# A change to a kernel

A Trainium2 kernel in raw Bass for eight cores. Each change is traced through the code before it is run; then its result is given, and at the end why.

## The inputs

From the reference program:

~~~python
kernel_name = 'mk_prb_d1_jaxref_1024_a4d800'
def setup_inputs(seed: int = 0):
    np.random.seed(seed)
    _w = jnp.asarray
    def _L0_attn_setup():
        import jax, jax.numpy as jnp
        import numpy as np
        B, S, H = (2, 8192, 1024)
        NUM_HEADS = 16
        HEAD_DIM = H // NUM_HEADS
        KERNEL = 7
        DILATION = 1
        SCALE = 1.0 / np.sqrt(HEAD_DIM)
        key = jax.random.key(seed)
        ks = jax.random.split(key, 9)
        init = 0.02
        return {'hidden_states': jax.random.normal(ks[0], (B, S, H), dtype=jnp.float32), 'w_q': jax.random.normal(ks[1], (H, H), dtype=jnp.float32) * init, 'b_q': jnp.zeros((H,), dtype=jnp.float32), 'w_k': jax.random.normal(ks[2], (H, H), dtype=jnp.float32) * init, 'b_k': jnp.zeros((H,), dtype=jnp.float32), 'w_v': jax.random.normal(ks[3], (H, H), dtype=jnp.float32) * init, 'b_v': jnp.zeros((H,), dtype=jnp.float32), 'w_o': jax.random.normal(ks[4], (H, H), dtype=jnp.float32) * init, 'b_o': jnp.zeros((H,), dtype=jnp.float32)}
    _L0_attn_in = _L0_attn_setup()
    def _L0_ffn_setup():
        import jax, jax.numpy as jnp
        import numpy as np
        EPS = 1e-05
        @jax.custom_vjp
        def ste_quantize(w):
            scale = jnp.maximum(jnp.mean(jnp.abs(w)), EPS)
            return jnp.clip(jnp.round(w / scale), -1.0, 1.0)
        def _ste_fwd(w):
            return (ste_quantize(w), None)
        def _ste_bwd(_, g):
            return (g,)
        ste_quantize.defvjp(_ste_fwd, _ste_bwd)
        key = jax.random.key(seed)
        k1, k2 = jax.random.split(key)
        x = jax.random.normal(k1, (8, 8192, 1024), dtype=jnp.float32)
        weight = jax.random.normal(k2, (1024, 1024), dtype=jnp.float32) * 0.02
        return {'x': x, 'weight': weight}
    _L0_ffn_in = _L0_ffn_setup()
    _d = {
        "L0_attn_hidden_states": _L0_attn_in["hidden_states"],
        "L0_attn_w_q": _L0_attn_in["w_q"],
        "L0_attn_b_q": _L0_attn_in["b_q"],
        "L0_attn_w_k": _L0_attn_in["w_k"],
        "L0_attn_b_k": _L0_attn_in["b_k"],
        "L0_attn_w_v": _L0_attn_in["w_v"],
        "L0_attn_b_v": _L0_attn_in["b_v"],
        "L0_attn_w_o": _L0_attn_in["w_o"],
        "L0_attn_b_o": _L0_attn_in["b_o"],
        "L0_ffn_weight": _L0_ffn_in["weight"],
    }
    _x0 = _d["L0_attn_hidden_states"]
    _d["L0_attn_hidden_states"] = jax.random.normal(jax.random.fold_in(jax.random.key(seed), 1), (2, 16384, 1024), dtype=_x0.dtype)
    del _x0
    return _d
~~~

## The kernel

This version passes the check below.

~~~python
import contextlib
import ml_dtypes
import numpy as np
import concourse.bass as bass
import concourse.mybir as mybir
from concourse.bass_utils import run_bass_kernel_spmd
F32 = mybir.dt.float32
BF16 = mybir.dt.bfloat16
AF = mybir.ActivationFunctionType
ALU = mybir.AluOpType
AX = mybir.AxisListType
H = 1024
NH = 16
NC = 8
OWN = 4096
TQ = 122
KW = 128
NW = 34
BW = 4
NB = (NW + BW - 1) // BW
ROWS = TQ * (NW - 1) + KW + 3
NEG = -1.0e30
def nwin(b):
    return min(BW, NW - BW * b)
def own_rows(i):
    return min(TQ, OWN - TQ * i)
class Queues:
    def __init__(self):
        self.items = {e: [] for e in ("sync", "gpsimd", "tensor", "vector", "scalar")}
        self.count = {}
        self.point = {}
        self.seen = {e: {} for e in self.items}
    def do(self, eng, f, key=None):
        sem = None
        if key is not None:
            sem = eng
            self.count[sem] = self.count.get(sem, 0) + 1
            self.point[key] = (sem, self.count[sem])
        self.items[eng].append((f, sem, 1))
    def dma(self, eng, slot, f, key):
        self.count[slot] = self.count.get(slot, 0) + 16
        self.point[key] = (slot, self.count[slot])
        self.items[eng].append((f, slot, 16))
    def need(self, eng, *keys):
        for key in keys:
            sem, value = self.point[key]
            if self.seen[eng].get(sem, 0) < value:
                self.seen[eng][sem] = value
                self.items[eng].append((None, sem, value))
def build_program():
    nc = bass.Bass("TRN2", target_bir_lowering=False)
    x_h = nc.dram_tensor("x", [ROWS, H], F32, kind="ExternalInput").ap()
    w_h = {n: nc.dram_tensor(n, [H, H], F32, kind="ExternalInput").ap()
           for n in ("wq", "wk", "wv", "wo", "wft")}
    bias_h = nc.dram_tensor("bias", [128, 24], F32, kind="ExternalInput").ap()
    bo_h = nc.dram_tensor("bo", [128, H], F32, kind="ExternalInput").ap()
    id_h = nc.dram_tensor("idm", [128, 128], BF16, kind="ExternalInput").ap()
    mk_h = nc.dram_tensor("mk", [128, 3 * KW], F32, kind="ExternalInput").ap()
    out_h = nc.dram_tensor("out", [OWN, H], F32, kind="ExternalOutput").ap()
    q = Queues()
    NX, NR = 3, 4
    slots = (["cm", "cb", "ci", "bo", "wq", "wk", "wv", "wo"] + [f"x{k}" for k in range(NX)] + [f"r{k}" for k in range(NR)]
             + [f"o{k}" for k in range(NR)] + [f"tx{k}" for k in range(2)] + [f"te{k}" for k in range(2)]
             + [f"f{k}" for k in range(8)])
    with contextlib.ExitStack() as st:
        def sb(name, cols, dt):
            return st.enter_context(nc.sbuf_tensor(name, [128, cols], dt))
        def ps(name, cols=1024, dt=F32):
            return st.enter_context(nc.psum_tensor(name, [128, cols], dt))
        w_b = {n: sb(n + "_b", 8 * H, BF16) for n in ("wq", "wk", "wv", "wo", "wft")}
        xnt = [sb(f"xnt{k}", 8 * BW * KW, BF16) for k in range(3)]
        qt = [sb(f"qt{k}", 8 * BW * TQ, BF16) for k in range(2)]
        kt = [sb(f"kt{k}", 8 * BW * KW, BF16) for k in range(2)]
        v_sb = [sb(f"v{k}", H, BF16) for k in range(2)]
        x_sb = [sb(f"x{k}", H, F32) for k in range(NX)]
        xn = [sb(f"xn{k}", H, BF16) for k in range(2)]
        sm = [sb(f"sm{k}", 8 * KW, F32) for k in range(2)]
        en = [sb(f"en{k}", 8 * KW, BF16) for k in range(2)]
        et2 = sb("et", 2 * H, BF16)
        et = [et2[:, H * k:H * k + H] for k in range(2)]
        wst = sb("wst", H, F32)
        idm = sb("idm_sb", 128, BF16)
        att = [sb(f"att{k}", 8 * TQ, BF16) for k in range(2)]
        xr = [sb(f"xr{k}", H, F32) for k in range(NR)]
        brow = sb("brow", H, F32)
        mk = sb("mk_sb", 3 * KW, F32)
        bias = sb("bias_sb", 24, F32)
        bq8 = sb("bq8", 8, F32)
        bvb = sb("bvb", 8 * 128, BF16)
        ones = sb("ones", 128, F32)
        cst = sb("cst", 4, F32)
        bst = [sb(f"bst{k}", 12, F32) for k in range(2)]
        mv = [sb(f"mv{k}", 4, F32) for k in range(2)]
        nmx = [sb(f"nmx{k}", 8, F32) for k in range(2)]
        den = [sb(f"den{k}", 8, F32) for k in range(2)]
        rec = [sb(f"rec{k}", 8, F32) for k in range(2)]
        wab = sb("wab", 16, F32)
        p_p, p_s, p_f = ps("p_p"), ps("p_s"), ps("p_f")
        p_a, p_t = ps("p_a", 512), ps("p_t", 1024, BF16)
        wf32 = ([xr[k][:, :] for k in range(NR)]
                + [xnt[2][:, 2 * H * k:2 * H * k + 2 * H].bitcast(F32) for k in range(2)]
                + [et2[:, :].bitcast(F32), wst[:, :]])
        sems = {n: st.enter_context(nc.semaphore("s_" + n))
                for n in ["sync", "gpsimd", "tensor", "vector", "scalar"] + slots}
        block = st.enter_context(nc.Block())
        def xw(b, c, w, lo, hi):
            return xnt[b % 3][:, w * H + c * KW + lo:w * H + c * KW + hi]
        def block_cols(b, k):
            return xnt[b % 3][:, :].rearrange("p (w c n) -> p w c n", w=BW, c=8, n=KW)[:, :, k, :]
        def weight_load(n):
            for k in range(4):
                q.dma("gpsimd", n, lambda e, k=k: e.dma_start(
                    w_b[n][:, 2 * k * H:(2 * k + 2) * H].rearrange("p (c n) -> p c n", c=2, n=H),
                    w_h[n][256 * k:256 * k + 256, :].rearrange("(c p) n -> p c n", c=2, p=128)),
                    ("w", n))
        def constant_load():
            q.dma("sync", "cb", lambda e: e.dma_start(bias[:, :], bias_h[:, :]), "bias")
            q.dma("sync", "cm", lambda e: e.dma_start(mk[:, :], mk_h[:, :]), "mk")
        def consts():
            q.do("vector", lambda e: e.memset(ones[:, :], 1.0))
            q.do("vector", lambda e: e.memset(cst[:, 0:1], 1e-5))
            for k in range(2):
                q.do("vector", lambda e, k=k: e.memset(en[k][:, :], 0.0), "en0")
            q.do("vector", lambda e: e.memset(cst[:, 1:2], -0.5), "cst")
        def bias_forms():
            q.need("vector", "bias")
            q.do("vector", lambda e: e.tensor_scalar_mul(bq8[:, :], bias[:, 0:8], 0.125), "bq8")
            q.do("vector", lambda e: e.tensor_copy(
                bvb[:, :].rearrange("p (c n) -> p c n", c=8, n=128),
                bias[:, 16:24][:, :, None].broadcast_to([128, 8, 128])), "bvb")
        def x_load(i):
            if i >= NX:
                q.need("sync", ("xn", i - NX))
            q.dma("sync", f"x{i % NX}", lambda e: e.dma_start(
                x_sb[i % NX][:, :], x_h[TQ * i:TQ * i + KW, :]), ("x", i))
        def layer_norm(i):
            b, w = divmod(i, BW)
            xs, bs, m, xo = x_sb[i % NX], bst[i % 2], mv[i % 2], xn[i % 2]
            q.need("vector", ("x", i), "cst")
            for k in range(2):
                q.do("vector", lambda e, k=k: e.bn_stats(
                    bs[:, 6 * k:6 * k + 6], xs[:, 512 * k:512 * k + 512]), ("bst", i, k))
            q.need("vector", ("bst", i, 1))
            if i >= 2:
                q.need("vector", ("xn", i - 2))
            q.do("vector", lambda e: e.bn_aggr(m[:, 0:2], bs[:, 0:12]), ("mv", i))
            q.need("scalar", ("mv", i))
            q.do("scalar", lambda e: e.activation(
                m[:, 2:3], m[:, 1:2], AF.Ln, bias=cst[:, 0:1]), ("ln", i))
            q.need("scalar", ("ln", i))
            q.do("scalar", lambda e: e.activation(
                m[:, 3:4], m[:, 2:3], AF.Exp, scale=cst[:, 1:2]), ("rstd", i))
        def normalise(i):
            b, w = divmod(i, BW)
            xs, m, xo = x_sb[i % NX], mv[i % 2], xn[i % 2]
            q.need("vector", ("rstd", i))
            if i >= 2:
                q.need("vector", ("txn" if i < 2 * BW + 2 else "xnt", i - 2))
            if i in (2 * BW, 2 * BW + 1):
                q.need("vector", "wft")
            q.do("vector", lambda e: e.tensor_scalar(
                xo[:, :], xs[:, :], m[:, 0:1], m[:, 3:4], ALU.subtract, ALU.mult), ("xn", i))
        def xnt_free(eng, i):
            if 2 * BW <= i < 3 * BW:
                q.need(eng, "wft")
            if i >= 3 * BW:
                q.need(eng, ("f", i - 3 * BW), ("v", i - 3 * BW), ("qk", i // BW - 3))
        def xnt_to(i):
            b, w = divmod(i, BW)
            return xnt[b % 3][:, w * H:w * H + H].rearrange("p (c n) -> p c n", c=8, n=KW)
        def xn_by_dma(i):
            q.need("sync", ("xn", i))
            xnt_free("sync", i)
            q.dma("sync", f"tx{i % 2}", lambda e: e.dma_start_transpose(xnt_to(i), xn[i % 2][:, :]),
                  ("xnt", i))
        def xn_by_pe(i):
            q.need("tensor", ("xn", i), "idm")
            if t_last:
                q.need("tensor", t_last[-1])
            for c in range(8):
                q.do("tensor", lambda e, c=c: e.transpose(
                    p_t[:, KW * c:KW * c + KW], xn[i % 2][:, 128 * c:128 * c + 128], idm[:, :]),
                    ("txn", i) if c == 7 else None)
            q.need("scalar", ("txn", i))
            q.do("scalar", lambda e: e.copy(
                xnt_to(i), p_t[:, :].rearrange("p (c n) -> p c n", c=8, n=KW)), ("xnt", i))
            t_last.append(("xnt", i))
        t_last = []
        jobs = [0]
        def next_bank():
            n = jobs[0]
            jobs[0] += 1
            if n >= 2:
                q.need("tensor", ("pev", n - 2))
            return n, p_p[:, 512 * (n % 2):512 * (n % 2) + 512]
        def q_job(b, c):
            n, bank = next_bank()
            nw = nwin(b)
            q.need("tensor", ("w", "wq"), *[("xnt", BW * b + w) for w in range(nw)])
            for k in range(8):
                q.do("tensor", lambda e, k=k: e.matmul(
                    bank[:, 0:TQ * nw],
                    w_b["wq"][:, k * H + 128 * c:k * H + 128 * c + 128],
                    block_cols(b, k)[:, 0:nw, 3:3 + TQ],
                    start=(k == 0), stop=(k == 7)), ("pj", n) if k == 7 else None)
            q.need("scalar", ("pj", n), "bq8")
            if b >= 2:
                q.need("scalar", ("s", BW * (b - 2) + BW - 1, 1))
            q.do("scalar", lambda e: e.activation(
                qt[b % 2][:, c * BW * TQ:c * BW * TQ + TQ * nw], bank[:, 0:TQ * nw], AF.Identity,
                bias=bq8[:, c:c + 1], scale=0.125), ("pev", n))
            q.point[("q", b, c)] = q.point[("pev", n)]
        def k_job(b, c):
            n, bank = next_bank()
            nw = nwin(b)
            q.need("tensor", ("w", "wk"), *[("xnt", BW * b + w) for w in range(nw)])
            for k in range(8):
                q.do("tensor", lambda e, k=k: e.matmul(
                    bank[:, 0:KW * nw],
                    w_b["wk"][:, k * H + 128 * c:k * H + 128 * c + 128],
                    block_cols(b, k)[:, 0:nw, :],
                    start=(k == 0), stop=(k == 7)), ("pj", n) if k == 7 else None)
            q.point[("qk", b)] = q.point[("pj", n)]
            q.need("vector", ("pj", n), "bias")
            if b >= 2:
                q.need("vector", ("s", BW * (b - 2) + BW - 1, 1))
            q.do("vector", lambda e: e.tensor_scalar(
                kt[b % 2][:, c * BW * KW:c * BW * KW + KW * nw], bank[:, 0:KW * nw],
                bias[:, 8 + c:9 + c], None, ALU.add), ("pev", n))
            q.point[("k", b, c)] = q.point[("pev", n)]
        def qk_part(b, part):
            for c in (2 * part, 2 * part + 1):
                q_job(b, c)
                k_job(b, c)
        v_open = {}
        def v_job(i, jh):
            b, w = divmod(i, BW)
            n, bank = next_bank()
            q.need("tensor", ("w", "wv"), ("xnt", i))
            for k in range(8):
                q.do("tensor", lambda e, k=k: e.matmul(
                    bank, xw(b, k, w, 0, KW),
                    w_b["wv"][:, k * H + 512 * jh:k * H + 512 * jh + 512],
                    start=(k == 0), stop=(k == 7)), ("pj", n) if k == 7 else None)
            if jh == 1:
                q.point[("v", i)] = q.point[("pj", n)]
            v_open[(i, jh)] = (n, bank)
        def v_evict(i, jh):
            n, bank = v_open.pop((i, jh))
            q.need("scalar", ("pj", n))
            if i >= 2:
                q.need("scalar", ("av", i - 2, 1))
            q.do("scalar", lambda e: e.copy(v_sb[i % 2][:, 512 * jh:512 * jh + 512], bank), ("pev", n))
            q.point[("vsb", i, jh)] = q.point[("pev", n)]
        def scores(i, hf):
            b, w = divmod(i, BW)
            for c in range(4 * hf, 4 * hf + 4):
                q.need("tensor", ("q", b, c), ("k", b, c))
            if i >= 1 or hf:
                q.need("tensor", ("sadd", i, 0) if hf else ("sadd", i - 1, 1))
            for c in range(4 * hf, 4 * hf + 4):
                for par in range(2):
                    col = 512 * par + KW * (c % 4)
                    rows = slice(64 * par, 64 * par + 64)
                    q.do("tensor", lambda e, c=c, col=col, rows=rows: e.matmul(
                        p_s[0:TQ, col:col + KW],
                        qt[b % 2][rows, c * BW * TQ + w * TQ:c * BW * TQ + w * TQ + TQ],
                        kt[b % 2][rows, c * BW * KW + w * KW:c * BW * KW + w * KW + KW],
                        start=True, stop=True),
                        ("s", i, hf) if (c % 4 == 3 and par == 1) else None)
        def heads(t, n=TQ):
            return t[0:n, :].rearrange("p (h n) -> p h n", h=8, n=KW)
        def mask_max(i, hf):
            mt = 0 if i == 0 else (2 if i == NW - 1 else 1)
            q.need("vector", ("s", i, hf), "mk")
            if i >= 1:
                q.need("vector", ("en", i - 1, hf))
            q.do("vector", lambda e: e.tensor_tensor(
                heads(sm[hf]), heads(p_s),
                mk[0:TQ, KW * mt:KW * mt + KW][:, None, :].broadcast_to([TQ, 8, KW]),
                ALU.add), ("sadd", i, hf))
            q.need("vector", ("sadd", i, hf))
            if i >= 1:
                q.need("vector", ("exp", i - 1, hf))
            q.do("vector", lambda e: e.tensor_reduce(
                nmx[hf][0:TQ, :], heads(sm[hf]), AX.X, ALU.max, negate=True), ("nmx", i, hf))
        def exps(i, hf, of=range(8)):
            q.need("scalar", ("nmx", i, hf))
            if i >= 1:
                q.need("scalar", ("rec", i - 1, hf))
            for h in of:
                q.do("scalar", lambda e, h=h: e.activation(
                    sm[hf][0:TQ, KW * h:KW * h + KW], sm[hf][0:TQ, KW * h:KW * h + KW], AF.Exp,
                    bias=nmx[hf][0:TQ, h:h + 1], accum_out=den[hf][0:TQ, h:h + 1]),
                    ("exp", i, hf) if h == 7 else None)
        def weights(i, hf):
            q.need("vector", ("exp", i, hf))
            q.do("vector", lambda e: e.reciprocal(rec[hf][0:TQ, :], den[hf][0:TQ, :]), ("rec", i, hf))
            q.need("vector", ("rec", i, hf))
            if i >= 1:
                q.need("vector", ("et", i - 1, hf))
            else:
                q.need("vector", "en0")
            q.do("vector", lambda e: e.tensor_tensor(
                heads(en[hf]), heads(sm[hf]),
                rec[hf][0:TQ, :][:, :, None].broadcast_to([TQ, 8, KW]), ALU.mult), ("en", i, hf))
        def e_transpose(i, hf):
            q.need("sync", ("en", i, hf), ("av", i - 1, hf) if i >= 1 else "wft")
            q.dma("sync", f"te{hf}", lambda e: e.dma_start_transpose(
                et[hf].rearrange("p (h n) -> p h n", h=8, n=KW), en[hf][:, :]), ("et", i, hf))
        def att_v(i, hf):
            q.need("tensor", ("et", i, hf), ("vsb", i, hf))
            if i >= 1 or hf:
                q.need("tensor", ("att", i, 0) if hf else ("att", i - 1, 1))
            for c in range(4):
                for par in range(2):
                    col, h = TQ * c, 4 * par + c
                    q.do("tensor", lambda e, c=4 * hf + c, par=par, col=col, h=h: e.matmul(
                        p_a[64 * par:64 * par + 64, col:col + TQ],
                        v_sb[i % 2][:, 128 * c + 64 * par:128 * c + 64 * par + 64],
                        et[hf][:, KW * h:KW * h + TQ],
                        start=True, stop=True), ("av", i, hf) if (c == 3 and par == 1) else None)
        def att_evict(i, hf):
            q.need("scalar", ("av", i, hf))
            if i >= 2:
                q.need("scalar", ("o", i - 2))
            q.do("scalar", lambda e: e.copy(
                att[i % 2][:, 4 * TQ * hf:4 * TQ * hf + 4 * TQ], p_a[:, 0:4 * TQ]), ("att", i, hf))
        def f_proj(i):
            b, w = divmod(i, BW)
            q.need("tensor", "wft")
            if i >= 1:
                q.need("tensor", ("out", i - 1))
            else:
                q.need("tensor", "brow")
            for k in range(8):
                for jh in range(2):
                    q.do("tensor", lambda e, k=k, jh=jh: e.matmul(
                        p_f[0:TQ, 512 * jh:512 * jh + 512], xw(b, k, w, 3, 3 + TQ),
                        w_b["wft"][:, k * H + 512 * jh:k * H + 512 * jh + 512],
                        start=(k == 0), stop=False), ("f", i) if (k == 7 and jh == 1) else None)
        def o_proj(i):
            q.need("tensor", ("w", "wo"), ("att", i, 0))
            for k in range(8):
                if k == 4:
                    q.need("tensor", ("att", i, 1))
                for jh in range(2):
                    q.do("tensor", lambda e, k=k, jh=jh: e.matmul(
                        p_f[0:TQ, 512 * jh:512 * jh + 512], att[i % 2][:, k * TQ:k * TQ + TQ],
                        w_b["wo"][:, k * H + 512 * jh:k * H + 512 * jh + 512],
                        start=False, stop=(k == 7)), ("o", i) if (k == 7 and jh == 1) else None)
        def xr_load(i):
            if i >= NR:
                q.need("sync", ("st", i - NR))
            else:
                q.need("sync", "wft")
            q.dma("sync", f"r{i % NR}", lambda e: e.dma_start(
                xr[i % NR][:, :], x_h[3 + TQ * i:3 + TQ * i + KW, :]), ("xr", i))
        def xr_bias(i):
            n = own_rows(i)
            q.need("gpsimd", ("xr", i), "brow")
            q.do("gpsimd", lambda e: e.tensor_tensor(
                xr[i % NR][0:n, :], xr[i % NR][0:n, :], brow[0:n, :], ALU.add), ("xrb", i))
        def out_add(i):
            n = own_rows(i)
            q.need("vector", ("o", i), ("xrb", i))
            q.do("vector", lambda e: e.tensor_tensor(
                xr[i % NR][0:n, :], p_f[0:n, :], xr[i % NR][0:n, :], ALU.add), ("out", i))
        def store(i):
            n = own_rows(i)
            q.need("sync", ("out", i))
            m = n // 16 * 16
            for lo, hi in ((0, m), (m, n)):
                q.dma("sync", f"o{i % NR}", lambda e, lo=lo, hi=hi: e.dma_start(
                    out_h[TQ * i + lo:TQ * i + hi, :], xr[i % NR][lo:hi, :]), ("st", i))
        def wf_load(k):
            q.need("sync", ("w", "wk"))
            q.dma("sync", f"f{k}", lambda e: e.dma_start(
                wf32[k], w_h["wft"][128 * k:128 * k + 128, :]), ("wf", k))
        def wf_abs(k):
            q.need("scalar", ("wf", k))
            q.do("scalar", lambda e: e.activation(
                w_b["wft"][:, k * H:(k + 1) * H], wf32[k], AF.Abs, accum_out=wab[:, k:k + 1]), ("wabs", k))
        def wf_scale():
            q.need("vector", ("wabs", 7))
            q.do("vector", lambda e: e.tensor_reduce(
                wab[:, 8:9], wab[:, 0:8], AX.X, ALU.add), "wsum")
            q.need("tensor", "wsum")
            q.do("tensor", lambda e: e.matmul(
                p_f[:, 0:1], ones[:, :], wab[:, 8:9], start=True, stop=True), "wtot")
            q.need("vector", "wtot")
            q.do("vector", lambda e: e.tensor_scalar(
                wab[:, 9:10], p_f[:, 0:1], 1.0 / (H * H), 1e-5, ALU.mult, ALU.max), "wscale")
            q.need("vector", "wscale")
            q.do("vector", lambda e: e.tensor_scalar_mul(wab[:, 10:11], wab[:, 9:10], 0.5))
            q.do("vector", lambda e: e.tensor_scalar_mul(wab[:, 11:12], wab[:, 9:10], -0.5), "wthr")
        def wf_tern(j, k):
            up, dn = w_b["wft"][:, k * H:(k + 1) * H], xn[j % 2]
            q.need("vector", "wthr", ("txn", 2 * BW - 1))
            if j >= 2:
                q.need("vector", ("tern", j - 2))
            q.do("vector", lambda e: e.tensor_scalar(
                up, wf32[k], wab[:, 10:11], wab[:, 9:10], ALU.is_gt, ALU.mult))
            q.do("vector", lambda e: e.tensor_scalar(
                dn[:, :], wf32[k], wab[:, 11:12], wab[:, 9:10], ALU.is_lt, ALU.mult), ("wdn", k))
            q.need("vector", ("wdn", k))
            q.do("vector", lambda e: e.tensor_tensor(up, up, dn[:, :], ALU.subtract), ("tern", j))
            q.point["wft"] = q.point[("tern", j)]
        def bias_row():
            q.need("tensor", ("w", "wo"), "bvb", "wthr")
            for k in range(8):
                for jh in range(2):
                    q.do("tensor", lambda e, k=k, jh=jh: e.matmul(
                        p_f[:, 512 * jh:512 * jh + 512], bvb[:, 128 * k:128 * k + 128],
                        w_b["wo"][:, k * H + 512 * jh:k * H + 512 * jh + 512],
                        start=(k == 0), stop=(k == 7)), "bvwo" if (k == 7 and jh == 1) else None)
            q.need("vector", "bvwo", "bo")
            q.do("vector", lambda e: e.tensor_tensor(
                brow[:, :], p_f[:, :], brow[:, :], ALU.add), "brow")
        AHEAD = 2 * BW
        def block_load(i):
            if i < NW:
                x_load(i)
        def load_norm(i):
            layer_norm(i)
            if i >= 1:
                normalise(i - 1)
                block_load(i - 1 + NX)
        x_load(0)
        q.dma("sync", "ci", lambda e: e.dma_start(idm[:, :], id_h[:, :]), "idm")
        x_load(1)
        constant_load()
        x_load(2)
        weight_load("wq")
        weight_load("wk")
        consts()
        load_norm(0)
        load_norm(1)
        xn_by_pe(0)
        load_norm(2)
        xn_by_pe(1)
        load_norm(3)
        xn_by_pe(2)
        bias_forms()
        load_norm(4)
        xn_by_pe(3)
        for c in range(8):
            q_job(0, c)
            if c in (0, 2, 4):
                load_norm(5 + c // 2)
            if c == 5:
                normalise(7)
                block_load(7 + NX)
            if c in (2, 4, 6):
                xn_by_pe(3 + c // 2)
        for k in range(8):
            wf_load(k)
        q.need("gpsimd", ("wf", 3))
        weight_load("wv")
        weight_load("wo")
        q.dma("sync", "bo", lambda e: e.dma_start(brow[:, :], bo_h[:, :]), "bo")
        k_job(0, 0)
        xn_by_pe(7)
        for c in range(1, 8):
            k_job(0, c)
        for k in range(8):
            wf_abs(k)
        qk_part(1, 0)
        scores(0, 0)
        mask_max(0, 0)
        exps(0, 0)
        wf_scale()
        terns = list(enumerate((6, 4, 5, 0, 1, 2, 3, 7)))
        qk_part(1, 1)
        scores(0, 1)
        for j, k in terns[:2]:
            wf_tern(j, k)
        mask_max(0, 1)
        exps(0, 1)
        weights(0, 0)
        qk_part(1, 2)
        for j, k in terns[2:4]:
            wf_tern(j, k)
        weights(0, 1)
        v_job(0, 0)
        v_job(0, 1)
        v_evict(0, 0)
        v_evict(0, 1)
        qk_part(1, 3)
        for j, k in terns[4:]:
            wf_tern(j, k)
        bias_row()
        e_transpose(0, 0)
        e_transpose(0, 1)
        xr_load(0)
        xr_load(1)
        xr_bias(0)
        for s in range(NW):
            b, w = divmod(s, BW)
            n = s + 1
            ahead = [i for i in ((AHEAD, AHEAD + 1) if s == 0 else (s + AHEAD + 1,)) if i < NW]
            qk = b >= 1 and b + 1 < NB
            if s + 2 < NW:
                xr_load(s + 2)
            if n < NW:
                xr_bias(n)
            if s >= 1:
                out_add(s - 1)
                store(s - 1)
            for i in ahead:
                layer_norm(i)
            if qk:
                q_job(b + 1, 2 * w)
                k_job(b + 1, 2 * w)
            if qk:
                q_job(b + 1, 2 * w + 1)
                k_job(b + 1, 2 * w + 1)
            if n < NW:
                scores(n, 0)
                mask_max(n, 0)
                v_job(n, 0)
                v_evict(n, 0)
                exps(n, 0)
            for i in ahead:
                normalise(i)
                xn_by_dma(i)
                block_load(i + NX)
            if n < NW:
                v_job(n, 1)
                v_evict(n, 1)
                scores(n, 1)
                mask_max(n, 1)
                weights(n, 0)
            att_v(s, 0)
            if n < NW:
                e_transpose(n, 0)
            att_evict(s, 0)
            f_proj(s)
            if n < NW:
                exps(n, 1, range(4))
            att_v(s, 1)
            att_evict(s, 1)
            if n < NW:
                exps(n, 1, range(4, 8))
                weights(n, 1)
                e_transpose(n, 1)
            o_proj(s)
        out_add(NW - 1)
        store(NW - 1)
        for i in range(NW - NR, NW):
            q.need("sync", ("st", i))
        def run(e, items):
            for f, sem, n in items:
                if f is None:
                    e.wait_ge(sems[sem], n)
                elif sem is None:
                    f(e)
                else:
                    f(e).then_inc(sems[sem], n)
        @block.sync
        def _(e):
            run(e, q.items["sync"])
        @block.gpsimd
        def _(e):
            run(e, q.items["gpsimd"])
        @block.tensor
        def _(e):
            run(e, q.items["tensor"])
        @block.vector
        def _(e):
            run(e, q.items["vector"])
        @block.scalar
        def _(e):
            run(e, q.items["scalar"])
    return nc
def make_masks(core):
    t = np.arange(128)[:, None]
    j = np.arange(KW)[None, :]
    band = (j >= t) & (j <= t + 6)
    m = np.stack([band, band, band])
    half = NC // 2
    if core % half == 0:
        m[0][:, :3] = False
    if core % half == half - 1:
        m[2][:, OWN + 3 - TQ * (NW - 1):] = False
    add = np.where(m, np.float32(0.0), np.float32(NEG)).astype(np.float32)
    return np.ascontiguousarray(add.transpose(1, 0, 2).reshape(128, 3 * KW))
def kernel(L0_attn_hidden_states, L0_attn_w_q, L0_attn_b_q, L0_attn_w_k, L0_attn_b_k,
           L0_attn_w_v, L0_attn_b_v, L0_attn_w_o, L0_attn_b_o, L0_ffn_weight):
    x = np.ascontiguousarray(np.asarray(L0_attn_hidden_states, dtype=np.float32).reshape(-1, H))
    n_tok = x.shape[0]
    assert n_tok == NC * OWN
    xp = np.concatenate([np.zeros((3, H), np.float32), x,
                         np.zeros((ROWS - OWN - 3, H), np.float32)], axis=0)
    def vec(b):
        return np.asarray(b, np.float32).reshape(8, 128).T
    shared = {
        "wq": np.ascontiguousarray(L0_attn_w_q, dtype=np.float32),
        "wk": np.ascontiguousarray(L0_attn_w_k, dtype=np.float32),
        "wv": np.ascontiguousarray(L0_attn_w_v, dtype=np.float32),
        "wo": np.ascontiguousarray(L0_attn_w_o, dtype=np.float32),
        "wft": np.ascontiguousarray(np.asarray(L0_ffn_weight, np.float32).T),
        "bias": np.ascontiguousarray(np.concatenate(
            [vec(L0_attn_b_q), vec(L0_attn_b_k), vec(L0_attn_b_v)], axis=1)),
        "bo": np.ascontiguousarray(np.broadcast_to(
            np.asarray(L0_attn_b_o, np.float32).reshape(1, H), (128, H))),
    }
    nc = build_program()
    in_maps = []
    for c in range(NC):
        in_maps.append({**shared, "idm": np.eye(128).astype(ml_dtypes.bfloat16), "x": np.ascontiguousarray(xp[c * OWN:c * OWN + ROWS]),
                        "mk": make_masks(c)})
    res = run_bass_kernel_spmd(nc, in_maps, core_ids=list(range(NC)))
    out = np.concatenate([r["out"] for r in res.results], axis=0)
    return out.reshape(2, n_tok // 2, H).astype(np.float32)
~~~

## The check

Each version is built for the chip and then run in the instruction-level simulator with its race detector on. The run must end, and the outputs must be finite and agree with the reference within bounds. A version can fail by a data race, a semaphore race, a deadlock, NaN or inf, wrong values, a read of memory that it has not written, or a refusal by the build. The simulator fills memory that was never written with NaN and refuses most reads of bytes that still belong to an earlier tile.

## Change 1, to the kernel above

~~~diff
--- before.py
+++ after.py
@@ -58,8 +58,8 @@
     mk_h = nc.dram_tensor("mk", [128, 3 * KW], F32, kind="ExternalInput").ap()
     out_h = nc.dram_tensor("out", [OWN, H], F32, kind="ExternalOutput").ap()
     q = Queues()
-    NX, NR = 3, 4
-    slots = (["cm", "cb", "ci", "bo", "wq", "wk", "wv", "wo"] + [f"x{k}" for k in range(NX)] + [f"r{k}" for k in range(NR)]
+    NX, NR, NP = 3, 4, 3
+    slots = (["cm", "cb", "ci", "bo"] + [f"{n}{k}" for n in ("wq", "wk", "wv", "wo") for k in range(2)] + [f"x{k}" for k in range(NX)] + [f"r{k}" for k in range(NR)]
              + [f"o{k}" for k in range(NR)] + [f"tx{k}" for k in range(2)] + [f"te{k}" for k in range(2)]
              + [f"f{k}" for k in range(8)])
     with contextlib.ExitStack() as st:
@@ -95,8 +95,9 @@
         den = [sb(f"den{k}", 8, F32) for k in range(2)]
         rec = [sb(f"rec{k}", 8, F32) for k in range(2)]
         wab = sb("wab", 16, F32)
-        p_p, p_s, p_f = ps("p_p"), ps("p_s"), ps("p_f")
-        p_a, p_t = ps("p_a", 512), ps("p_t", 1024, BF16)
+        p_p, p_s, p_f = ps("p_p", 512 * NP), ps("p_s"), ps("p_f")
+        p_a = ps("p_a", 512)
+        p_t = p_a[:, :].bitcast(BF16)
         wf32 = ([xr[k][:, :] for k in range(NR)]
                 + [xnt[2][:, 2 * H * k:2 * H * k + 2 * H].bitcast(F32) for k in range(2)]
                 + [et2[:, :].bitcast(F32), wst[:, :]])
@@ -107,12 +108,13 @@
             return xnt[b % 3][:, w * H + c * KW + lo:w * H + c * KW + hi]
         def block_cols(b, k):
             return xnt[b % 3][:, :].rearrange("p (w c n) -> p w c n", w=BW, c=8, n=KW)[:, :, k, :]
-        def weight_load(n):
-            for k in range(4):
-                q.dma("gpsimd", n, lambda e, k=k: e.dma_start(
-                    w_b[n][:, 2 * k * H:(2 * k + 2) * H].rearrange("p (c n) -> p c n", c=2, n=H),
-                    w_h[n][256 * k:256 * k + 256, :].rearrange("(c p) n -> p c n", c=2, p=128)),
-                    ("w", n))
+        def weight_load(n, half):
+            cols = slice(512 * half, 512 * half + 512)
+            for k in range(2):
+                q.dma("gpsimd", f"{n}{half}", lambda e, k=k: e.dma_start(
+                    w_b[n][:, 4 * k * H:(4 * k + 4) * H].rearrange("p (c n) -> p c n", c=4, n=H)[:, :, cols],
+                    w_h[n][512 * k:512 * k + 512, cols].rearrange("(c p) n -> p c n", c=4, p=128)),
+                    ("w", n, half))
         def constant_load():
             q.dma("sync", "cb", lambda e: e.dma_start(bias[:, :], bias_h[:, :]), "bias")
             q.dma("sync", "cm", lambda e: e.dma_start(mk[:, :], mk_h[:, :]), "mk")
@@ -134,8 +136,7 @@
             q.dma("sync", f"x{i % NX}", lambda e: e.dma_start(
                 x_sb[i % NX][:, :], x_h[TQ * i:TQ * i + KW, :]), ("x", i))
         def layer_norm(i):
-            b, w = divmod(i, BW)
-            xs, bs, m, xo = x_sb[i % NX], bst[i % 2], mv[i % 2], xn[i % 2]
+            xs, bs, m = x_sb[i % NX], bst[i % 2], mv[i % 2]
             q.need("vector", ("x", i), "cst")
             for k in range(2):
                 q.do("vector", lambda e, k=k: e.bn_stats(
@@ -162,7 +163,7 @@
                 xo[:, :], xs[:, :], m[:, 0:1], m[:, 3:4], ALU.subtract, ALU.mult), ("xn", i))
         def xnt_free(eng, i):
             if 2 * BW <= i < 3 * BW:
-                q.need(eng, "wft")
+                q.need(eng, ("ternk", 4 + (i - 2 * BW) // 2))
             if i >= 3 * BW:
                 q.need(eng, ("f", i - 3 * BW), ("v", i - 3 * BW), ("qk", i // BW - 3))
         def xnt_to(i):
@@ -183,20 +184,20 @@
                     ("txn", i) if c == 7 else None)
             q.need("scalar", ("txn", i))
             q.do("scalar", lambda e: e.copy(
-                xnt_to(i), p_t[:, :].rearrange("p (c n) -> p c n", c=8, n=KW)), ("xnt", i))
+                xnt_to(i), p_t.rearrange("p (c n) -> p c n", c=8, n=KW)), ("xnt", i))
             t_last.append(("xnt", i))
         t_last = []
         jobs = [0]
         def next_bank():
             n = jobs[0]
             jobs[0] += 1
-            if n >= 2:
-                q.need("tensor", ("pev", n - 2))
-            return n, p_p[:, 512 * (n % 2):512 * (n % 2) + 512]
+            if n >= NP:
+                q.need("tensor", ("pev", n - NP))
+            return n, p_p[:, 512 * (n % NP):512 * (n % NP) + 512]
         def q_job(b, c):
             n, bank = next_bank()
             nw = nwin(b)
-            q.need("tensor", ("w", "wq"), *[("xnt", BW * b + w) for w in range(nw)])
+            q.need("tensor", ("w", "wq", c // 4), *[("xnt", BW * b + w) for w in range(nw)])
             for k in range(8):
                 q.do("tensor", lambda e, k=k: e.matmul(
                     bank[:, 0:TQ * nw],
@@ -210,10 +211,10 @@
                 qt[b % 2][:, c * BW * TQ:c * BW * TQ + TQ * nw], bank[:, 0:TQ * nw], AF.Identity,
                 bias=bq8[:, c:c + 1], scale=0.125), ("pev", n))
             q.point[("q", b, c)] = q.point[("pev", n)]
-        def k_job(b, c):
+        def k_job(b, c, by="vector"):
             n, bank = next_bank()
             nw = nwin(b)
-            q.need("tensor", ("w", "wk"), *[("xnt", BW * b + w) for w in range(nw)])
+            q.need("tensor", ("w", "wk", c // 4), *[("xnt", BW * b + w) for w in range(nw)])
             for k in range(8):
                 q.do("tensor", lambda e, k=k: e.matmul(
                     bank[:, 0:KW * nw],
@@ -221,22 +222,22 @@
                     block_cols(b, k)[:, 0:nw, :],
                     start=(k == 0), stop=(k == 7)), ("pj", n) if k == 7 else None)
             q.point[("qk", b)] = q.point[("pj", n)]
-            q.need("vector", ("pj", n), "bias")
+            q.need(by, ("pj", n), "bias")
             if b >= 2:
-                q.need("vector", ("s", BW * (b - 2) + BW - 1, 1))
-            q.do("vector", lambda e: e.tensor_scalar(
-                kt[b % 2][:, c * BW * KW:c * BW * KW + KW * nw], bank[:, 0:KW * nw],
-                bias[:, 8 + c:9 + c], None, ALU.add), ("pev", n))
+                q.need(by, ("s", BW * (b - 2) + BW - 1, 1))
+            to = kt[b % 2][:, c * BW * KW:c * BW * KW + KW * nw]
+            if by == "vector":
+                q.do("vector", lambda e: e.tensor_scalar(
+                    to, bank[:, 0:KW * nw], bias[:, 8 + c:9 + c], None, ALU.add), ("pev", n))
+            else:
+                q.do("scalar", lambda e: e.activation(
+                    to, bank[:, 0:KW * nw], AF.Identity, bias=bias[:, 8 + c:9 + c]), ("pev", n))
             q.point[("k", b, c)] = q.point[("pev", n)]
-        def qk_part(b, part):
-            for c in (2 * part, 2 * part + 1):
-                q_job(b, c)
-                k_job(b, c)
         v_open = {}
         def v_job(i, jh):
             b, w = divmod(i, BW)
             n, bank = next_bank()
-            q.need("tensor", ("w", "wv"), ("xnt", i))
+            q.need("tensor", ("w", "wv", jh), ("xnt", i))
             for k in range(8):
                 q.do("tensor", lambda e, k=k: e.matmul(
                     bank, xw(b, k, w, 0, KW),
@@ -305,7 +306,7 @@
                 heads(en[hf]), heads(sm[hf]),
                 rec[hf][0:TQ, :][:, :, None].broadcast_to([TQ, 8, KW]), ALU.mult), ("en", i, hf))
         def e_transpose(i, hf):
-            q.need("sync", ("en", i, hf), ("av", i - 1, hf) if i >= 1 else "wft")
+            q.need("sync", ("en", i, hf), ("av", i - 1, hf) if i >= 1 else ("ternk", 6))
             q.dma("sync", f"te{hf}", lambda e: e.dma_start_transpose(
                 et[hf].rearrange("p (h n) -> p h n", h=8, n=KW), en[hf][:, :]), ("et", i, hf))
         def att_v(i, hf):
@@ -331,8 +332,6 @@
             q.need("tensor", "wft")
             if i >= 1:
                 q.need("tensor", ("out", i - 1))
-            else:
-                q.need("tensor", "brow")
             for k in range(8):
                 for jh in range(2):
                     q.do("tensor", lambda e, k=k, jh=jh: e.matmul(
@@ -340,7 +339,7 @@
                         w_b["wft"][:, k * H + 512 * jh:k * H + 512 * jh + 512],
                         start=(k == 0), stop=False), ("f", i) if (k == 7 and jh == 1) else None)
         def o_proj(i):
-            q.need("tensor", ("w", "wo"), ("att", i, 0))
+            q.need("tensor", ("w", "wo", 0), ("w", "wo", 1), ("att", i, 0))
             for k in range(8):
                 if k == 4:
                     q.need("tensor", ("att", i, 1))
@@ -353,7 +352,7 @@
             if i >= NR:
                 q.need("sync", ("st", i - NR))
             else:
-                q.need("sync", "wft")
+                q.need("sync", ("ternk", i))
             q.dma("sync", f"r{i % NR}", lambda e: e.dma_start(
                 xr[i % NR][:, :], x_h[3 + TQ * i:3 + TQ * i + KW, :]), ("xr", i))
         def xr_bias(i):
@@ -374,15 +373,19 @@
                 q.dma("sync", f"o{i % NR}", lambda e, lo=lo, hi=hi: e.dma_start(
                     out_h[TQ * i + lo:TQ * i + hi, :], xr[i % NR][lo:hi, :]), ("st", i))
         def wf_load(k):
-            q.need("sync", ("w", "wk"))
             q.dma("sync", f"f{k}", lambda e: e.dma_start(
                 wf32[k], w_h["wft"][128 * k:128 * k + 128, :]), ("wf", k))
-        def wf_abs(k):
-            q.need("scalar", ("wf", k))
-            q.do("scalar", lambda e: e.activation(
-                w_b["wft"][:, k * H:(k + 1) * H], wf32[k], AF.Abs, accum_out=wab[:, k:k + 1]), ("wabs", k))
+        def wf_abs(k, by):
+            q.need(by, ("wf", k))
+            if by == "vector":
+                q.do("vector", lambda e: e.tensor_reduce(
+                    wab[:, k:k + 1], wf32[k], AX.X, ALU.add, apply_absolute_value=True), ("wabs", k))
+            else:
+                q.do("scalar", lambda e: e.activation(
+                    w_b["wft"][:, k * H:(k + 1) * H], wf32[k], AF.Abs, accum_out=wab[:, k:k + 1]),
+                    ("wabs", k))
         def wf_scale():
-            q.need("vector", ("wabs", 7))
+            q.need("vector", *[("wabs", k) for k in range(8)])
             q.do("vector", lambda e: e.tensor_reduce(
                 wab[:, 8:9], wab[:, 0:8], AX.X, ALU.add), "wsum")
             q.need("tensor", "wsum")
@@ -405,96 +408,109 @@
                 dn[:, :], wf32[k], wab[:, 11:12], wab[:, 9:10], ALU.is_lt, ALU.mult), ("wdn", k))
             q.need("vector", ("wdn", k))
             q.do("vector", lambda e: e.tensor_tensor(up, up, dn[:, :], ALU.subtract), ("tern", j))
-            q.point["wft"] = q.point[("tern", j)]
+            q.point["wft"] = q.point[("ternk", k)] = q.point[("tern", j)]
         def bias_row():
-            q.need("tensor", ("w", "wo"), "bvb", "wthr")
-            for k in range(8):
-                for jh in range(2):
-                    q.do("tensor", lambda e, k=k, jh=jh: e.matmul(
-                        p_f[:, 512 * jh:512 * jh + 512], bvb[:, 128 * k:128 * k + 128],
+            for jh in range(2):
+                n, bank = next_bank()
+                q.need("tensor", ("w", "wo", jh), "bvb")
+                for k in range(8):
+                    q.do("tensor", lambda e, k=k: e.matmul(
+                        bank, bvb[:, 128 * k:128 * k + 128],
                         w_b["wo"][:, k * H + 512 * jh:k * H + 512 * jh + 512],
-                        start=(k == 0), stop=(k == 7)), "bvwo" if (k == 7 and jh == 1) else None)
-            q.need("vector", "bvwo", "bo")
-            q.do("vector", lambda e: e.tensor_tensor(
-                brow[:, :], p_f[:, :], brow[:, :], ALU.add), "brow")
+                        start=(k == 0), stop=(k == 7)), ("pj", n) if k == 7 else None)
+                q.need("vector", ("pj", n), "bo")
+                q.do("vector", lambda e: e.tensor_tensor(
+                    brow[:, 512 * jh:512 * jh + 512], bank, brow[:, 512 * jh:512 * jh + 512],
+                    ALU.add), ("pev", n))
+                q.point["brow"] = q.point[("pev", n)]
         AHEAD = 2 * BW
         def block_load(i):
             if i < NW:
                 x_load(i)
-        def load_norm(i):
-            layer_norm(i)
-            if i >= 1:
-                normalise(i - 1)
-                block_load(i - 1 + NX)
         x_load(0)
         q.dma("sync", "ci", lambda e: e.dma_start(idm[:, :], id_h[:, :]), "idm")
         x_load(1)
         constant_load()
         x_load(2)
-        weight_load("wq")
-        weight_load("wk")
+        q.need("gpsimd", ("x", 1))
+        weight_load("wq", 0)
+        weight_load("wq", 1)
+        weight_load("wk", 0)
+        weight_load("wk", 1)
         consts()
-        load_norm(0)
-        load_norm(1)
+        layer_norm(0)
+        layer_norm(1)
+        normalise(0)
+        x_load(3)
         xn_by_pe(0)
-        load_norm(2)
+        layer_norm(2)
+        normalise(1)
         xn_by_pe(1)
-        load_norm(3)
+        layer_norm(3)
+        normalise(2)
         xn_by_pe(2)
         bias_forms()
-        load_norm(4)
+        normalise(3)
         xn_by_pe(3)
+        q.need("sync", ("w", "wq", 1))
+        x_load(4)
+        q.need("sync", ("w", "wk", 0))
+        x_load(5)
+        x_load(6)
         for c in range(8):
             q_job(0, c)
-            if c in (0, 2, 4):
-                load_norm(5 + c // 2)
-            if c == 5:
-                normalise(7)
-                block_load(7 + NX)
-            if c in (2, 4, 6):
-                xn_by_pe(3 + c // 2)
+        layer_norm(4)
+        normalise(4)
+        x_load(7)
         for k in range(8):
             wf_load(k)
-        q.need("gpsimd", ("wf", 3))
-        weight_load("wv")
-        weight_load("wo")
+        q.need("gpsimd", ("wf", 5))
+        weight_load("wv", 0)
+        weight_load("wv", 1)
+        weight_load("wo", 0)
+        weight_load("wo", 1)
         q.dma("sync", "bo", lambda e: e.dma_start(brow[:, :], bo_h[:, :]), "bo")
-        k_job(0, 0)
-        xn_by_pe(7)
-        for c in range(1, 8):
+        for c in range(8):
             k_job(0, c)
-        for k in range(8):
-            wf_abs(k)
-        qk_part(1, 0)
+            if c % 2 == 1:
+                xn_by_pe(4 + c // 2)
+                if c < 7:
+                    layer_norm(5 + c // 2)
+                    normalise(5 + c // 2)
+        for i in range(2 * BW, 2 * BW + NX):
+            x_load(i)
         scores(0, 0)
         mask_max(0, 0)
-        exps(0, 0)
+        scores(0, 1)
+        mask_max(0, 1)
+        for c in range(8):
+            q_job(1, c)
+            if c >= 1:
+                exps(0, (c - 1) // 4, range(2 * ((c - 1) % 4), 2 * ((c - 1) % 4) + 2))
+            if c in (5, 6, 7):
+                wf_abs({5: 1, 6: 4, 7: 6}[c], "scalar")
+        exps(0, 1, range(6, 8))
+        wf_abs(0, "vector")
+        wf_abs(2, "vector")
+        weights(0, 0)
+        for k in (3, 5, 7):
+            wf_abs(k, "vector")
+        weights(0, 1)
+        k_job(1, 0, "scalar")
+        k_job(1, 1, "scalar")
         wf_scale()
-        terns = list(enumerate((6, 4, 5, 0, 1, 2, 3, 7)))
-        qk_part(1, 1)
-        scores(0, 1)
-        for j, k in terns[:2]:
+        for j, k in enumerate((6, 4, 5, 0, 1, 2, 3, 7)):
             wf_tern(j, k)
-        mask_max(0, 1)
-        exps(0, 1)
-        weights(0, 0)
-        qk_part(1, 2)
-        for j, k in terns[2:4]:
-            wf_tern(j, k)
-        weights(0, 1)
+        for c in range(2, 8):
+            k_job(1, c, "scalar")
         v_job(0, 0)
+        v_evict(0, 0)
         v_job(0, 1)
-        v_evict(0, 0)
         v_evict(0, 1)
-        qk_part(1, 3)
-        for j, k in terns[4:]:
-            wf_tern(j, k)
-        bias_row()
         e_transpose(0, 0)
         e_transpose(0, 1)
         xr_load(0)
         xr_load(1)
-        xr_bias(0)
         for s in range(NW):
             b, w = divmod(s, BW)
             n = s + 1
@@ -502,19 +518,15 @@
             qk = b >= 1 and b + 1 < NB
             if s + 2 < NW:
                 xr_load(s + 2)
-            if n < NW:
-                xr_bias(n)
             if s >= 1:
+                if n < NW:
+                    xr_bias(n)
                 out_add(s - 1)
                 store(s - 1)
-            for i in ahead:
-                layer_norm(i)
             if qk:
-                q_job(b + 1, 2 * w)
-                k_job(b + 1, 2 * w)
-            if qk:
-                q_job(b + 1, 2 * w + 1)
-                k_job(b + 1, 2 * w + 1)
+                for c in (2 * w, 2 * w + 1):
+                    q_job(b + 1, c)
+                    k_job(b + 1, c)
             if n < NW:
                 scores(n, 0)
                 mask_max(n, 0)
@@ -522,20 +534,27 @@
                 v_evict(n, 0)
                 exps(n, 0)
             for i in ahead:
-                normalise(i)
-                xn_by_dma(i)
-                block_load(i + NX)
+                layer_norm(i)
             if n < NW:
                 v_job(n, 1)
                 v_evict(n, 1)
                 scores(n, 1)
                 mask_max(n, 1)
+            for i in ahead:
+                normalise(i)
+                xn_by_dma(i)
+                block_load(i + NX)
+            if n < NW:
                 weights(n, 0)
             att_v(s, 0)
+            att_evict(s, 0)
             if n < NW:
                 e_transpose(n, 0)
-            att_evict(s, 0)
             f_proj(s)
+            if s == 0:
+                bias_row()
+                xr_bias(0)
+                xr_bias(1)
             if n < NW:
                 exps(n, 1, range(4))
             att_v(s, 1)
~~~

### Trace

1. Hunks in order.
- Slots: each weight gets two semaphores (`wq0`, `wq1`, ...); `NP = 3`.
- PSUM: `p_p` grows to three banks; `p_t` becomes a BF16 view of `p_a`.
- `weight_load(n, half)`: two DMAs per column half.
- `xnt_free`, `xr_load`, `e_transpose`: waits on `"wft"` become `("ternk", k)`.
- `next_bank`: rotation over `NP` banks.
- `q_job`, `k_job`, `v_job`, `o_proj`: waits per half; `k_job` may evict on scalar.
- `f_proj`: the `"brow"` wait goes.
- `wf_load`: the `wk` wait goes. `wf_abs` may run on vector.
- `bias_row`: moves from `p_f` to two rotating banks, one per `jh`.
- Prologue and loop: reordered; `bias_row` now runs at `s == 0` after `f_proj(0)`.

2. PSUM space. `p_p` takes 3 banks, `p_s` 2, `p_f` 2, `p_a` 1, which makes 8 of 8 banks. The old sum was 2+2+2+1+1, also 8. It fits.

3. Does `p_t` over `p_a` collide? The last user of `p_t` is the scalar copy of `xn_by_pe(7)`, keyed `("xnt", 7)`. The first writer of `p_a` is `att_v(0, 0)` on tensor. Before it, tensor runs `q_job(1, 0)`, which waits for `("xnt", 4)` to `("xnt", 7)`. The bank is free by then. Successive transposes wait on `t_last[-1]`.

4. Weight halves. `wq0` receives two increments of 16, and the recorded point is 32, the full count of both DMAs. The DMA page of the Trainium skill says only the full count means all data landed, and 32 is that. Columns `512*half` onward match `c // 4`: `c = 3` reads columns 384 to 511 and `c = 4` starts at 512. Row chunk `4k + c` holds rows `512k + 128c`, as the matmuls expect.

5. Prologue norms. `x_load(3)` needs `("xn", 0)`, already created. `x_load(4..6)` need xn 1, 2, 3, all created by `normalise(3)`. `x_load(7)` needs xn 4, and `x_load(8..10)` need xn 5, 6, 7. `layer_norm(i)` needs `("xn", i-2)`, which exists at every call. Sync reaches the `wf_load`s after xn 4; gpsimd waits on `("wf", 5)`; vector gets to xn 4 without wv or wo. No cycle appears.

6. Wf staging. `wf32[0..3]` are `xr`, 4 and 5 are `xnt[2]` windows 0-1 and 2-3, 6 is `et2`, 7 is `wst`; none is used earlier. `xnt_free` maps windows 8, 9 to k=4 and 10, 11 to k=5, which matches the bytes. `e_transpose(0, hf)` waits on k=6, the `et2` holder. `xr_load(i)` waits on k=i. Each `ternk` follows `wscale`, which follows all eight `wabs`, the scalar ones for 1, 4, 6 included. These close.

7. Is `p_f` free for `f_proj(0)`? Its previous use is the `wtot` column, read by vector for `wscale`. Tensor waits on `"wft"`, the last tern, which is later on vector. Removing the `"brow"` wait is sound, since `bias_row` no longer touches `p_f`.

8. Scalar eviction of `k_job(1, c)` waits for `pj` and `"bias"`, writes `kt[1]`, and records `("pev", n)` on scalar. `scores` waits on each `("k", b, c)`, so a mix of engines is covered.

9. `bias_row`, run by hand. Jobs before it: 8 `q_job(0)`, 8 `k_job(0)`, 8 `q_job(1)`, 8 `k_job(1)`, 2 `v_job(0)`, 2 `v_job(1)`, so 36. The passes therefore draw n=36 (bank 0) and n=37 (bank 1). The recorded callables are `lambda e, k=k: e.matmul(bank, ..., w_b["wo"][:, k * H + 512 * jh:...])` and `lambda e: e.tensor_tensor(brow[:, 512 * jh:...], bank, ...)`. Only `k` is bound as a default. When do they run? `Queues.do` only appends `f`, and `run` calls `f(e)` after the whole schedule is built. `bank` and `jh` are locals of one call of `bias_row`, reassigned by the second pass. The removed code bound `jh=jh` and had no `bank`.

10. So what is emitted? All sixteen matmuls write bank 1 of `p_p` with `jh = 1`, and both adds do `brow[:, 512:1024] += bank 1`. The waits were recorded eagerly, with the original numbers:
- group 36: tensor waits `("pev", 33)`, `("w", "wo", 0)`, then writes bank 1, with `pj 36` on its last matmul;
- group 37: tensor waits `("pev", 34)`, `("w", "wo", 1)`, then writes bank 1 again;
- vector waits `("pj", 36)`, `"bo"`, reads bank 1 (`pev 36`), then waits `("pj", 37)` and reads bank 1 again.

11. Is the first add ordered before group 37? Group 37 needs nothing from vector's `pev 36`; `pev 34` is scalar's eviction of `v_job(1, 0)`. Tensor goes directly from group 36 to group 37, while vector becomes eligible to read bank 1 at `pj 36`. Nothing orders the two. The PSUM page of the Trainium skill says a TensorE write against a VectorE read on one bank and quadrant raises `PSUM_COLLISION`, so this is a genuine conflict on all four quadrants.

12. Further damage from the same capture. Group 36 writes bank 1 while waiting only for `pev 33`, and bank 1's tenant is job 34. Group 36 also reads columns 512 onward of `wo` while waiting only for half 0, against the half 1 DMA. The second add reads `brow` written by the first with no wait on `pev 36`; the VectorE page says a same-engine read after write is not safe by itself.

13. Would values show it? `b_v` is zeros, so `bvb` is zero and every product is 0 once `wo` has finite data; `brow` stays `b_o`, also zero. Final numbers would agree, so wrong values are not the route of failure.

14. Are other new closures affected? `weight_load` binds `k`, while `n`, `half` and `cols` are constant per call. `k_job`'s `to` and `bank` are assigned once per call. `wf_abs` likewise. Only `bias_row` reassigns captured names.

15. Remaining loop moves. `xr_bias(0)` and `xr_bias(1)` run at s=0, and s=1 adds 2; each precedes its `out_add`. `layer_norm` after `exps(n, 0)` gives scalar work whose `mv` input vector issues before `mask_max(n, 1)`. No cycle is visible.

16. Ranking. The unordered write and read of `p_p` bank 1 between group 37 and the first `brow` add is present on every schedule; the early `wo` read and the job 34 overlap depend on timing. The forecast is a data race reported at `bias_row`, during s=0.

Verdict before the run: it fails with a data race (chance of passing: 4 in 100).

### Result

The version failed with a data race.

~~~text
RaceCondition: Single-core race (core 0)
READ(wo_b) without proper synchronization with prior op WRITE(wo_b) that updates s_wo1 to 16, but this READ only waited on s_wo1 >= 0. The prior op is SDMA packets on SWDGE queue 0 (qPoolDynamic) engines 0,1,2,3,4,5,6,7,8,9,10,11,12,13,14,15 (#14 on engine 0).
Prior Instruction I-547 :  PL DMACopy out=[dt.bfloat16@wo_b_set+512:[[8192, 128], [1024, 4], [1, 512]]] in=[dt.float32@wo_set+512:[[1024, 128], [131072, 4], [1, 512]]] queue=qPoolDynamic mode=Copy oob_is_err=True cce_op=AluOpType.bypass single_packet=False ant_dge_precooked=False  update:S[s_wo1]+=16
Current Instruction I-1088 :  PE Matmult out=[dt.float32@p_p_set+512:[[1536, 128], [1, 512]]] in=[dt.bfloat16@wo_b_set+512:[[8192, 128], [1, 512]], dt.bfloat16@bvb_set:[[1024, 128], [1, 128]]] start_tensor_calc=True stop_tensor_calc=False tile_size=(128, 128) tile_position=(0, 0) 
~~~

## Trying a fix

Steps 9, 10 and 12 hold. I-1088 is a start matmul of group 36: it writes p_p+512 (bank 1) and reads wo_b+512 after waiting only for half 0, hence s_wo1 >= 0. The unbound `bank` and `jh` must be fixed per pass, in matmul and add alike.

~~~diff
--- before.py
+++ after.py
@@ -415,10 +415,10 @@
                 q.need("tensor", ("w", "wo", jh), "bvb")
                 for k in range(8):
-                    q.do("tensor", lambda e, k=k: e.matmul(
+                    q.do("tensor", lambda e, k=k, jh=jh, bank=bank: e.matmul(
                         bank, bvb[:, 128 * k:128 * k + 128],
                         w_b["wo"][:, k * H + 512 * jh:k * H + 512 * jh + 512],
                         start=(k == 0), stop=(k == 7)), ("pj", n) if k == 7 else None)
                 q.need("vector", ("pj", n), "bo")
-                q.do("vector", lambda e: e.tensor_tensor(
+                q.do("vector", lambda e, jh=jh, bank=bank: e.tensor_tensor(
                     brow[:, 512 * jh:512 * jh + 512], bank, brow[:, 512 * jh:512 * jh + 512],
                     ALU.add), ("pev", n))
~~~

Group 36 now writes bank 0 after `pev 33` and reads `wo` half 0; group 37 writes bank 1 after `pev 34` and reads half 1. The adds touch disjoint halves of `brow`, and `xr_bias` waits for the later one. No instruction, wait or byte is added. The remaining risk is a fault later in the loop that this early stop hid, such as around the moved `layer_norm` or `xr_bias`; recounting their waits shows none. Chance of passing: 90 in 100.

The patched version passed the check.

The run confirms that binding `bank` and `jh` in both callables removes the reported `wo_b` race, and that no second fault hid behind it in the simulator; the patched version was not run on a chip. The patch cures the fault. It adds no wait and keeps the three banks, the half loads and the move of `bias_row`. The two changed lines, in the matmul and in the add, ran together, so neither is proven alone. The code shows no other place to mend.

## Why change 1 failed

The deciding rule is Python late binding, seen in the code: a queued lambda reads `bank` and `jh` when `run` calls it, while `need` records its waits at once. In the passing kernel `jh=jh` was a default, `p_f` was fixed, and one `("w", "wo")` wait covered all of `wo`.

A chip could be harmed: the same PSUM page says such a collision corrupts reads and ends with status 1004. Whether `wo` would still be landing is not shown.

The trace in hindsight. The trace's forecast was right in kind and place. Steps 9 and 10 decided it, and step 12 names the pair in the message.

Step 16 is false where it says "the early `wo` read and the job 34 overlap depend on timing", setting them below group 37. Group 36's waits for half 1 and for `pev 34` are missing on every schedule just as much, and the detector stopped in group 36, before group 37 begins. Step 13 claims too much with "Final numbers would agree": it leaves out step 12's job 34 overlap, in which group 36 could overwrite the result of `v_job(1, 0)` in bank 1 before scalar evicts it, since no wait orders the two.

The results settle the late binding and the `wo` read. The failing run does not test the bank 1 conflict, the job 34 overlap or the `brow` read after write. The patched version has none of these three, since 36 mod 3 is 0 and the halves are separate.

To carry over. When a loop variable drops out of a lambda's defaults, or a loop starts to assign a name that a queued lambda uses, check what the lambda reads when it finally runs against the waits recorded at once in each pass.
